# A change to a kernel

A Trainium2 kernel in raw Bass. Each change is traced through the code before it is run; then its result is given, and at the end why.

## The inputs

From the reference program:

~~~python
kernel_name = 'mk_gnn_preln_d4_gnn_r32_5a5eee'
~~~

The reference program's inputs, by name, type and shape:

~~~text
x: float32 [50000, 128]
src: int32 [50000]
dst: int32 [50000]
edge_weight: float32 [50000]
L0_gnn_W1: float32 [128, 128]
L0_gnn_b1: float32 [128]
L0_gnn_W2: float32 [128, 128]
L0_gnn_b2: float32 [128]
L1_gnn_W: float32 [128, 256]
L1_gnn_b: float32 [128]
L2_gnn_W_self1: float32 [128, 256]
L2_gnn_W_neigh1: float32 [128, 256]
L2_gnn_b1: float32 [256]
L2_gnn_W_self2: float32 [256, 128]
L2_gnn_W_neigh2: float32 [256, 128]
L2_gnn_b2: float32 [128]
L3_gnn_We1: float32 [257, 128]
L3_gnn_be1: float32 [128]
L3_gnn_We2: float32 [128, 128]
L3_gnn_be2: float32 [128]
L3_gnn_Wu1: float32 [256, 128]
L3_gnn_bu1: float32 [128]
L3_gnn_Wu2: float32 [128, 128]
L3_gnn_bu2: float32 [128]
L3_gnn_gamma: float32 [128]
L3_gnn_beta: float32 [128]
~~~

## The kernel

This version passes the check below. Parts that the changes do not touch are left out, as marked.

~~~python
from contextlib import ExitStack
import concourse.bass as bass
from concourse import mybir
F32 = mybir.dt.float32
F16 = mybir.dt.float16
I32 = mybir.dt.int32
ALU = mybir.AluOpType
ACT = mybir.ActivationFunctionType
ds = bass.ds
P = 128
NODES = 50000
EDGES = 50000
BLOCKS = 392
TILES = 392
NP = BLOCKS * P
PAD_NODE = NP - 1
FULL = NODES // P
REST = NODES - FULL * P
# ... lines 19 to 25 stand in the diff
Q4 = 4
BC = BLOCKS // Q4
GROUPS = BLOCKS // Q4
TURNS = GROUPS // 2
RING = 32
GC = 4
# ... lines 32 to 36 left out
class Chain:
    def __init__(self, eng, sem):
        self.eng, self.sem, self.done, self.i, self.k, self.per = eng, sem, 0, None, 0, 0
# ... lines 40 to 45 left out
    def link(self, ins):
        ins.then_inc(self.sem, 1)
        if self.i is None:
            self.done += 1
            self.eng.wait_ge(self.sem, self.done)
        else:
            self.k += 1
            self.eng.wait_ge(self.sem, self.i * self.per + (self.done - self.first * self.per + self.k))
def staggered(eng, parts, chain=None, links=0):
    most = max(lag for lag, _ in parts)
    first = max(1, (most + 3) // 2)
    for n in range(2 * first):
        for lag, do in parts:
            if n >= lag:
                do(*divmod(n - lag, 2))
    with eng.Fori(first, TURNS) as i:
        if chain:
            chain.turn(i, 2 * links, first)
        for b in range(2):
            for lag, do in parts:
                back, parity = divmod(b - lag, 2)
                do(i + back, parity)
        if chain:
            chain.over(TURNS)
    for n in range(GROUPS, GROUPS + most):
        for lag, do in parts:
            if n - lag < GROUPS:
                do(*divmod(n - lag, 2))
def program(nc, a, out):
    with ExitStack() as ctx, ExitStack() as early:
        def sb(name, shape, dt=F32):
            return ctx.enter_context(nc.sbuf_tensor(name, shape, dt))
        def tmp(name, shape, dt=F32):
            return early.enter_context(nc.sbuf_tensor(name, shape, dt))
        def sem(name):
            return ctx.enter_context(nc.semaphore(name))
# ... lines 82 to 92 left out
        deg_row = dram("deg_row", [BLOCKS, P])
# ... lines 94 to 96 left out
        def q(t):
            return t.rearrange("p (j d) -> p j d", j=Q4)
        def four(t):
            return t[:, :].rearrange("p (o d) -> p o d", o=1).broadcast_to([P, Q4, P])
        ident = sb("ident", [P, P])
# ... lines 102 to 105 left out
        nsr = sb("nsr", [P, BLOCKS]); ndr = sb("ndr", [P, BLOCKS]); rdr = sb("rdr", [P, BLOCKS])
# ... lines 107 to 111 left out
        w1 = sb("w1", [P, P]); w2 = sb("w2", [P, P]); wlT = sb("wlT", [P, 2, P])
# ... lines 113 to 122 left out
        XB = sb("XB", [P, 2, W4]); Z = sb("Z", [P, 2, W4]); HO = sb("HO", [P, 2, W4]); HT = sb("HT", [P, 2, W4])
        T1 = sb("T1", [P, 2, W4]); T2 = sb("T2", [P, 2, W4])
        MV = sb("MV", [P, 2, Q4, 2]); ST = sb("ST", [P, 2, Q4, 6]); SC = sb("SC", [P, 2, Q4]); BI = sb("BI", [P, 2, Q4]); SD = sb("SD", [P, 2, Q4]); epsc = sb("epsc", [P, 1])
        src_o = tmp("src_o", [P, TILES], I32); dst_o = tmp("dst_o", [P, TILES], I32); ew_o = tmp("ew_o", [P, TILES])
        iota_i = tmp("iota_i", [P, STEPS], I32); iota_h = tmp("iota_h", [P, BLOCKS], F16)
        upper = tmp("upper", [P, P]); upper_h = tmp("upper_h", [P, P], F16)
        lower_h = tmp("lower_h", [P, P], F16); ones_h = tmp("ones_h", [P, P], F16)
        part_i = tmp("part_i", [P, 1], I32); part_f = tmp("part_f", [P, 1])
        cut_i = tmp("cut_i", [P, TILES], I32)
# ... lines 132 to 138 stand in the diff
        pair_in = tmp("pair_in", [BC, Q4, 2]); rho = tmp("rho", [BC, Q4]); before = tmp("before", [BC, Q4])
        before_i = tmp("before_i", [BC, Q4], I32); first = tmp("first", [BC, Q4]); start = tmp("start", [BC, Q4])
        diag = tmp("diag", [BC, Q4, BC]); blk = tmp("blk", [BC, Q4])
        tri = tmp("tri", [BC, BLOCKS]); prec = tmp("prec", [BC, Q4, BLOCKS]); perm = tmp("perm", [BC, Q4, BLOCKS])
        dT = tmp("dT", [BC, 2, W4]); blkrep = tmp("blkrep", [BC, Q4, P]); nblk = tmp("nblk", [BC, Q4, P])
        dgT = tmp("dgT", [BC, W4])
# ... lines 145 to 151 left out
        posf = tmp("posf", [P, 2 * CH])
        pos_i = [tmp(f"pos_i{k}", [P, CH], I32) for k in range(2)]
        pack = [tmp(f"pack{k}", [P, CH, 4], I32) for k in range(2)]
        e_in = tmp("e_in", [BC, Q4, P * 4], I32); e_f = tmp("e_f", [BC, P]); e_dst = tmp("e_dst", [BC, Q4, P])
# ... lines 156 to 162 stand in the diff
        H = sb("H", [P, 2, 2, W4])
        ES = sb("ES", [P, 2, W4])
        RB = [w42[0:1, :, :, :].rearrange("p h k d -> p (h k d)"), w31[0:1, :, :].rearrange("p h d -> p (h d)")]
        pw = ctx.enter_context(nc.psum_tensor("pw", [P, 3 * W4], F32))
# ... lines 167 to 173 stand in the diff
        s_cd = sem("count_diag"); s_cr = sem("count_rows"); s_pr = sem("precedence"); s_ro = sem("rank_sums")
        s_pm = sem("permutation"); s_dt = sem("degrees_turned"); s_dd = sem("degrees_turned_read"); s_dp = sem("degrees_permuted")
        s_dg = sem("degree_rank_order"); s_dgt = sem("degree_rows"); s_dgc = sem("degree_rows_read"); s_dr = sem("degree_rows_stored")
        s_tabm = sem("table_products"); s_tabr = sem("table_reads"); s_ge = sem("table_masks")
        s_diag = sem("diag_made"); s_base = sem("rank_bases"); s_rk = sem("rank_onehots")
        s_rank = sem("rank_products"); s_rr = sem("rank_reads"); s_pack = pair("rows_packed")
        s_scat = pair("rows_placed"); s_el = sem("sorted_loaded"); s_ec = sem("sorted_cast")
        s_et = sem("sorted_turned"); s_er = sem("sorted_read"); s_sel = sem("tile_masks"); s_selm = sem("tile_products")
        s_rel = sem("walk_ready"); s_wt = sem("weights_turned"); s_ezero = sem("message_tail_zeroed"); s_tq = sem("message_steps_stored"); s_steps = sem("message_steps_loaded")
        tiles_ready = sem("tiles_ready"); win_done = sem("windows_done"); oh_ready = sem("onehots_ready")
        ev_dve = sem("carry_added"); ev_act = sem("sums_copied")
        chunk_in = [sem(f"chunk_gathered{k}") for k in range(RING // GC)]
        idx_own = sem("indices_copied")
        paced = sem("paced")
        link_v = sem("vector_link")
        s_var = sem("variances_made"); s_sd = sem("deviations_made"); s_pre = sem("rows_prepared"); s_ho = sem("rows_normed"); s_tr = sem("rows_turned"); s_ht = sem("turned_copied")
        s_mm = sem("products_made"); s_t1 = sem("table_copied"); s_t2 = sem("state_added")
        s_mma = sem("hidden_products"); s_hid = sem("hidden_made"); s_z6 = sem("updated_normed"); s_nrm = sem("updated_scaled"); s_fin = sem("output_made")
        s_es = sem("edges_summed"); s_gl = sem("messages_made")
# ... lines 193 to 202 stand in the diff
        def turns(d, w, i=0):
            return i * TURN[w][min(d, 6)] + TURNS * sum(TURN[w][:d])
        def need(eng, s, value):
            if not isinstance(value, int) or value > 0:
                eng.wait_ge(s, value)
        def settled(eng, d):
            for what, sems in (("st", st), ("sv", sv), ("sh", sh), ("sq", sq)):
                for k in range(2):
                    need(eng, sems[k], turns(d + 1, what))
# ... lines 212 to 220 left out
        def stand(eng):
            eng.sem_inc(paced, 1)
        @block.sync
        def _(sp):
# ... lines 225 to 251 left out
            for dst_, src_ in loads:
                sp.dma_start(dst_, src_, allow_slow_non_contiguous=True).then_inc(s_w, 16)
            sp.wait_ge(s_const, 3)
            sp.dma_start(e_d[TILES * P:(TILES + US) * P].rearrange("(t p) d -> p t d", p=P),
                         zero[:, :].rearrange("p (t d) -> p t d", t=1).broadcast_to([P, US, P])).then_inc(s_ezero, 16)
# ... lines 257 to 265 stand in the diff
                        sp.dma_start(q(XB[:, b, :])[:, 2 * h:2 * h + 2, :], x_rows[g][:, 2 * h:2 * h + 2, :]).then_inc(in_[b], 16)
                    return
                r0 = (GROUPS - 1) * W4
                sp.dma_start(q(XB[:, b, :])[:, 0:2, :], a["x"][r0:r0 + 2 * P].rearrange("(j p) d -> p j d", p=P)).then_inc(in_[b], 16)
                sp.dma_start(q(XB[:, b, :])[0:REST, 2, :], rest(0)).then_inc(in_[b], 16)
            def store0(i, b):
# ... lines 272 to 284 stand in the diff
            sp.sem_inc(s_tq, 1)
            def spots(g):
                return entries(sp, tab_s[0:1, ds(g * Q4, Q4)], Q4, (BLOCKS - 1) * P)
            def placed(d, table, buf, ready, done):
                def do(i, b):
                    g = 2 * i + b
                    sp.wait_ge(ready[0], g + (at(d, ready[1]) + 1))
                    stand(sp)
                    for j, r in enumerate(spots(g)):
                        sp.dma_start(table[ds(r, P), :], q(buf[:, b, :])[:, j, :]).then_inc(done[b], 16)
                return do
            def whole_rows(d, table, buf, ready, done):
                def do(i, b):
                    g = 2 * i + b
                    sp.wait_ge(ready[0], g + (at(d, ready[1]) + 1))
                    stand(sp)
                    sp.dma_start(table[g], buf[:, b, :]).then_inc(done[b], 16)
                return do
            def loaded(d, table, buf, free, done):
                def do(i, b):
                    g = 2 * i + b
                    need(sp, free[0], g + (at(d, free[1]) - 1))
                    stand(sp)
                    sp.dma_start(buf[:, b, :] if len(buf.shape) == 3 else buf[:, b, 0, :], table[g]).then_inc(done[b], 16)
# ... lines 309 to 364 left out
            def load6(i, b):
# ... lines 366 to 369 left out
                sp.dma_start(RB[b], deg_row.rearrange("(g j) p -> g (j p)", j=Q4)[ds(g, 1), :]).then_inc(in_[b], 16)
            def store6(i, b):
# ... lines 372 to 374 left out
                for j, r in enumerate(spots(g)):
                    if isinstance(g, int) and g == GROUPS - 1 and j >= 2:
                        part = slice((j - 2) * (REST // 2), (j - 1) * (REST // 2))
                        sp.dma_start(rest(6)[part], q(T2[:, b, :])[part, 2, :]).then_inc(st[b], 16)
                        continue
                    r = nc.s_assert_within(r, 0, (FULL - 1) * P, skip_runtime_bounds_check_because="the last two ranks are the last two blocks")
                    sp.dma_start(out[ds(r, P), :], q(T2[:, b, :])[:, j, :]).then_inc(st[b], 16)
            staggered(sp, [(0, store_edges), (5, load_edges), (LEADE + 2, load6), (LEADE + 6, store6), (LEADE + 4, late6)])
            for k in range(2):
                sp.wait_ge(st[k], turns(7, "st"))
        @block.gpsimd
        def _(pool):
            nc.gpsimd.memset(src_o[:], PAD_NODE).then_inc(s_pad, 1)
# ... lines 388 to 394 stand in the diff
            nc.gpsimd.iota(part_i[:], [[1, 1]], base=0, channel_multiplier=1).then_inc(s_const, 1)
            pool.wait_ge(s_const, 4)
            nc.gpsimd.affine_select(out=ident[:], in_=zero[:], compare_op=ALU.not_equal, fill=1.0, base=0,
# ... lines 398 to 406 stand in the diff
                    stand(pool)
                    for j in range(CH):
                        nc.gpsimd.indirect_dma_start(
                            out=edges, out_offset=bass.IndirectOffsetOnAxis(ap=pos_i[b][:, j:j + 1], axis=0),
                            in_=pack[b][:, j, :], in_offset=None).then_inc(s_scat[b], 16)
# ... lines 412 to 415 left out
            def lists(turn, h, both):
                col = turn * (16 * GC) + h * (8 * GC)
# ... lines 418 to 481 left out
        def _(act):
            def copy(dst_, src_):
                return nc.scalar.activation(dst_, src_, ACT.Copy)
# ... lines 485 to 498 stand in the diff
                    last.then_inc(s_ho, 1)
                return do
            def deviations(d, free):
                def do(i, b):
                    g = 2 * i + b
                    act.wait_ge(s_var, g + (at(d, "var") + 1))
                    need(act, free[0], g + free[1] - 1)
                    stand(act)
                    nc.scalar.activation(SD[:, b, :], MV[:, b, :, 1], ACT.Sqrt, bias=epsc[:, 0:1]).then_inc(s_sd, 1)
                return do
            def turned(d):
                def do(i, b):
                    g = 2 * i + b
                    act.wait_ge(s_tr, g + (at(d, "tr") + 1))
                    if d in (4, 6):
                        need(act, s_mma, g + (at(d, "mma") - 1))
                    elif d != 3:
                        need(act, s_mm, g + (at(d, "mm") - 1))
                    if d in (3, 5):
                        need(act, sh[b], turns(d, "sh", i))
                    stand(act)
                    copy(HT[:, b, :], pt[:, :]).then_inc(s_ht, 1)
                return do
            def product(d):
                def do(i, b):
                    g = 2 * i + b
                    act.wait_ge(s_mm, g + (at(d, "mm") + 1))
# ... lines 526 to 532 stand in the diff
                    copy(q(T1[:, b, :]), bank).then_inc(s_t1, 1)
                return do
            def sums(ph):
                def do(i, b):
                    w = 2 * i + b
                    spot = entries(act, tab_a12[0:1, ds(w, 1), 0:2].rearrange("o w k -> o (w k)"), 2, (AGR - 1) * W4)
                    act.wait_ge(win_done, w + (WINS * ph + 1))
                    need(act, s_pre, w + (at(ph + 1, "pre") - 1))
                    need(act, ev_act, w + WINS * ph)
                    stand(act)
# ... lines 543 to 549 stand in the diff
            staggered(act, [(2, normed(1, Z)), (0, sums(0)), (3, product(1)), (2, turned(1))])
            settled(act, 1)
            staggered(act, [(2, deviations(2, (s_pre, at(2, "pre")))), (2, normed(2, Z)), (0, sums(1)), (3, product(2)), (2, turned(2))])
            settled(act, 2)
            staggered(act, [(2, deviations(3, (s_pre, at(3, "pre")))), (2, normed(3, Z)), (0, sums(2)), (2, turned(3))])
            def hidden4(i, b):
# ... lines 556 to 560 left out
                nc.scalar.activation(H[:, b, 1, :], ps[5], ACT.Relu, bias=b1col[:, 1:2]).then_inc(s_hid, 1)
# ... lines 562 to 576 left out
            def normed6(i, b):
# ... lines 578 to 581 left out
                for j in range(Q4):
                    last = nc.scalar.activation(q(HO[:, b, :])[:, j, :], q(Z[:, b, :])[:, j, :], ACT.Identity,
                                                scale=SC[:, b, j:j + 1], bias=BI[:, b, j:j + 1])
# ... lines 585 to 588 left out
        def _(pe):
            mm = nc.tensor.matmul
            pe.wait_ge(s_cv, 4)
# ... lines 592 to 594 left out
            nc.tensor.transpose(ps[6][:, 2 * P:3 * P], we2[:, :], ident[:, :]).then_inc(s_wt, 1)
            pe.wait_ge(s_wt, 2)
            mm(ps[7][:, 0:P], we2T[:, :], wu1[:, 1, :], start=True, stop=True)
# ... lines 598 to 614 stand in the diff
            last.then_inc(s_dt, 1)
            pe.wait_ge(s_cd, 1)
            for c in range(Q4):
# ... lines 618 to 635 left out
            for k in range(Q4):
                last = mm(ps[2][:, 0:BLOCKS], blkrep[:, k, :], perm[:, k, :], start=(k == 0), stop=(k == Q4 - 1))
            last.then_inc(s_dp, 1)
            pe.wait_ge(s_dg, 1)
# ... lines 640 to 653 stand in the diff
                if kind >= 2:
                    pe.wait_ge(s_tabr, kind - 1)
                for c in range(Q4):
# ... lines 657 to 691 stand in the diff
                    pe.wait_ge(s_er, n - 1)
                nc.tensor.transpose(ps[n % 2][:, 0:BC], e_f[:, :], ident[0:BC, 0:BC]).then_inc(s_et, 1)
# ... lines 694 to 703 left out
            def walk(ph):
                if ph == 5:
                    pe.wait_ge(s_steps, 16)
                def do(i, b):
# ... lines 708 to 741 left out
            def out4(i, b):
# ... lines 743 to 746 left out
                for j in range(Q4):
                    half = ps[6 + j // 2][:, (j % 2) * 2 * P:(j % 2 + 1) * 2 * P]
# ... lines 749 to 772 left out
        def _(dve):
            v = nc.vector
            chain = Chain(dve, link_v)
# ... lines 776 to 780 left out
            dve.wait_ge(s_const, 6)
            v.tensor_copy(iota_f[:], iota_i[:]).then_inc(s_cv, 1)
            v.tensor_copy(iota_h[:], iota_i[:, 0:BLOCKS]).then_inc(s_cv, 1)
# ... lines 784 to 787 left out
            v.tensor_tensor(lower_h[:], ones_h[:], upper_h[:], ALU.subtract).then_inc(s_cv, 1)
            dve.wait_ge(s_cv, 3)
            dve.wait_ge(s_load, 96)
            for t, lo, hi in ((src_o, slo, shi), (dst_o, dlo, dhi)):
                link(v.tensor_scalar(cut_i[:], t[:], P - 1, None, ALU.bitwise_and))
# ... lines 793 to 798 stand in the diff
            v.tensor_copy(wlT[:, 0, :], ps[6][:, P:2 * P])
            v.tensor_copy(wlT[:, 1, :], ps[6][:, 0:P])
            v.tensor_copy(we2T[:, :], ps[6][:, 2 * P:3 * P]).then_inc(s_wt, 1)
            dve.wait_ge(s_wt, 3)
# ... lines 803 to 830 stand in the diff
            v.tensor_tensor(cntk[:, Q4 - 1:Q4], cnt[:, Q4 - 1:Q4], big[:, :], ALU.add)
            v.memset(pair_in[:, :, 0], 1.0)
# ... lines 833 to 845 left out
            dve.sem_inc(s_pr, 1)
# ... lines 847 to 865 left out
            v.tensor_copy(degr[:, :], ps[0][:, 0:BLOCKS]).then_inc(s_dg, 1)
            dve.wait_ge(s_dg, 1)
            v.tensor_scalar(ndr[:, :], degr[:, :], 1.0, None, ALU.max).then_inc(s_clamp, 1)
            link(v.tensor_scalar(dclamp[:, :], degr[:, :], 1.0, None, ALU.max))
            v.reciprocal(rdr[:, :], dclamp[:, :])
# ... lines 871 to 894 stand in the diff
                for c in range(Q4):
                    if n:
                        dve.wait_ge(s_tabm, n)
                    n += 1
                    col = (first if kind == 2 else start)[:, c:c + 1]
                    v.tensor_scalar(ge[:, 0:TABW[kind]], iota_f[0:BC, lo:lo + TABW[kind]], col, None, ALU.is_ge).then_inc(s_ge, 1)
# ... lines 901 to 907 left out
                dve.sem_inc(s_tabr, 1)
# ... lines 909 to 929 left out
            for k in range(3):
                link(v.tensor_scalar(gk[:, k, :], g_f[:, :], float(k), None, ALU.add))
                link(v.tensor_scalar(gw[:, k, :], gk[:, k, :], float(AGR), float(-AGR), ALU.is_ge, ALU.mult))
                link(v.tensor_tensor(gk[:, k, :], gk[:, k, :], gw[:, k, :], ALU.add))
# ... lines 934 to 947 stand in the diff
                    dve.wait_ge(s_sd, g + (at(d, "sd") + 1))
                    if d == 6:
                        need(dve, s_nrm, g - 1)
                    else:
                        need(dve, s_ho, g + (at(d, "ho") - 1))
                    link(v.reciprocal(SC[:, b, :], SD[:, b, :]))
                    if scale is not None:
# ... lines 955 to 967 stand in the diff
                part = slice(c * BC, (c + 1) * BC)
                if n:
# ... lines 970 to 977 left out
            for c in range(Q4):
                if c:
                    dve.wait_ge(s_selm, 2 * c - 1)
                v.tensor_scalar(sel[:, 0, :], t_bc[:, :], blk[:, c:c + 1], None, ALU.is_equal).then_inc(s_sel, 1)
                if c:
                    dve.wait_ge(s_selm, 2 * c)
                v.tensor_scalar(sel[:, 1, :], b_row[0:BC, :], rho[:, c:c + 1], None, ALU.is_equal).then_inc(s_sel, 1)
# ... lines 985 to 992 left out
            def onehots(ph):
                def do(i, b):
                    w = 2 * i + b
                    need(dve, win_done, w + (WINS * ph - 1))
                    lanes = lane[:, :].rearrange("p (o d) -> p o d", o=1).broadcast_to([P, US, P])
                    ids = dstrel[:, ds(w * US, US)].rearrange("p (s o) -> p s o", o=1).broadcast_to([P, US, P])
                    v.tensor_tensor(OH[:, b * US:(b + 1) * US, :], lanes, ids, ALU.is_equal).then_inc(oh_ready, 1)
                return do
            def carry(ph):
                def do(i, b):
                    w = 2 * i + b
                    spot = entries(dve, tab_a0[0:1, ds(w, 1)], 1, (AGR - 1) * W4)[0]
                    dve.wait_ge(win_done, w + (WINS * ph + 1))
                    need(dve, ev_act, w + WINS * ph)
                    need(dve, ev_dve, w + WINS * ph)
                    cell = AG[:, ds(spot, W4)]
                    v.tensor_tensor(cell, cell, ps[0], ALU.add).then_inc(ev_dve, 1)
# ... lines 1010 to 1024 left out
            def pre1(i, b):
# ... lines 1026 to 1028 left out
                scaled(i, b, ndr, lambda j: b1bc[:, :]).then_inc(s_pre, 1)
            settled(dve, 0)
            staggered(dve, [(2, carry(0)), (0, onehots(0)), (3, pre1)])
            def pre(d, col, bias):
                def do(i, b):
                    g = 2 * i + b
                    dve.wait_ge(in_[b], turns(d, "in", i) + TURN["in"][d])
                    if bias is not None:
                        link(v.tensor_tensor(q(XB[:, b, :]), q(XB[:, b, :]), four(bias), ALU.add))
                    summed(d - 1, g)
                    need(dve, s_ho, g + (at(d, "ho") - 1))
# ... lines 1040 to 1046 stand in the diff
                return bank.rearrange("p (j k d) -> p j k d", j=Q4, k=2)[:, :, 1, :]
            def added(d, other, done, what):
                def do(i, b):
                    g = 2 * i + b
                    dve.wait_ge(s_t1, g + (at(d, "t1") + 1))
                    need(dve, done[b], turns(d, what, i))
                    v.tensor_tensor(q(T2[:, b, :]), upper_half(d, b), other(b), ALU.add).then_inc(s_t2, 1)
# ... lines 1054 to 1077 left out
            def edges6(i, b):
                c = 2 * i + b
                dve.wait_ge(tiles_ready, c * GC + (TILES * 5 + GC))
# ... lines 1081 to 1085 left out
                v.tensor_tensor(q(ES[:, b, :]), q(ES[:, b, :]), M[:, (2 + b) * GC:(3 + b) * GC, :], ALU.add).then_inc(s_es, 1)
            def pre6(i, b):
# ... lines 1088 to 1090 left out
                v.tensor_copy(T1[:, b, :], held(i, b)).then_inc(s_pre, 1)
            def updated(i, b):
                g = 2 * i + b
# ... lines 1094 to 1100 stand in the diff
                link(v.tensor_tensor(q(XB[:, b, :]), q(XB[:, b, :]), four(bet), ALU.add))
                dve.wait_ge(s_nrm, g + 1)
                need(dve, st[b], turns(6, "st", i))
                link(v.tensor_tensor(q(T2[:, b, :]), q(HO[:, b, :]), four(gam), ALU.mult))
                v.tensor_tensor(T2[:, b, :], T2[:, b, :], XB[:, b, :], ALU.add).then_inc(s_fin, 1)
# ... lines 1106 to 1125 left out
~~~

## The check

Each version is built for the chip and then run in the instruction-level simulator with its race detector on. The run must end, and the outputs must be finite and agree with the reference within bounds. A version can fail by a data race, a semaphore race, a deadlock, NaN or inf, wrong values, a read of memory that it has not written, or a refusal by the build. The simulator fills memory that was never written with NaN and refuses most reads of bytes that still belong to an earlier tile.

## Change 1, to the kernel above

~~~diff
--- before.py
+++ after.py
@@ -19,7 +19,7 @@
 STEPS = TILES + BLOCKS
 US = 8
 WINS = STEPS // US
-CH = 7
+CH = 4
 CHUNKS = TILES // CH
 NLOADS = 24
 TABW = [512, STEPS - 512, TILES]
@@ -132,7 +132,10 @@
         slo = tmp("slo", [P, TILES]); shi = tmp("shi", [P, TILES])
         dlo = tmp("dlo", [P, TILES]); dhi = tmp("dhi", [P, TILES + 1])
         oh_lo = tmp("oh_lo", [P, 4, P], F16); oh_hi = tmp("oh_hi", [P, 4, BLOCKS], F16)
-        oh_bk = tmp("oh_bk", [P, CH, BLOCKS], F16)
+        sg_lo = tmp("sg_lo", [P, 4, P], F16); sg_hi = tmp("sg_hi", [P, 4, BLOCKS], F16)
+        steps_c = tmp("steps_c", [P, BLOCKS]); steps_d2 = tmp("steps_d2", [P, BLOCKS]); dmat = tmp("dmat", [P, P])
+        mvx = tmp("mvx", [P, BLOCKS, 2]); sdx = tmp("sdx", [P, BLOCKS]); scx = tmp("scx", [P, BLOCKS]); bix = tmp("bix", [P, BLOCKS])
+        oh_bk = tmp("oh_bk", [P, 2 * CH, BLOCKS], F16)
         junk = tmp("junk", [P, 2, BLOCKS])
         deg = tmp("deg", [P, BLOCKS]); dego = tmp("dego", [P, BLOCKS]); degr = tmp("degr", [P, BLOCKS]); dclamp = tmp("dclamp", [P, BLOCKS])
         cnt = tmp("cnt", [BC, Q4]); cntk = tmp("cntk", [BC, Q4]); big = tmp("big", [BC, 1])
@@ -156,7 +159,7 @@
         sel = tmp("sel", [BC, 2, STEPS])
         wl = tmp("wl", [P, 2 * P]); we2 = tmp("we2", [P, P]); we2T = tmp("we2T", [P, P]); be2col = tmp("be2col", [P, 1])
         ones = tmp("ones", [P, P]); zero = tmp("zero", [P, P])
-        iota_f = tmp("iota_f", [P, STEPS]); nsrc = tmp("nsrc", [P, BLOCKS]); mhalf = tmp("mhalf", [P, BLOCKS]); tab_q = tmp("tab_q", [1, WINS, 16], I32)
+        iota_f = tmp("iota_f", [P, STEPS]); nsrc = tmp("nsrc", [P, BLOCKS]); tab_q = tmp("tab_q", [1, WINS, 16], I32)
         early.close()
         AG = sb("AG", [P, AGR * W4])
         M = sb("M", [P, RING, P]); OH = sb("OH", [P, 2 * US, P])
@@ -167,7 +170,7 @@
         pt = ctx.enter_context(nc.psum_tensor("pt", [P, W4], F32))
         pm = ctx.enter_context(nc.psum_tensor("pm", [P, 4 * W4], F32))
         ps = [pw[:, 0:W4], pw[:, W4:2 * W4], pw[:, 2 * W4:3 * W4], pt[:, :]] + [pm[:, k * W4:(k + 1) * W4] for k in range(4)]
-        s_clamp = sem("degrees_clamped"); s_pow = sem("norms_made"); s_const = sem("consts_made"); s_cv = sem("consts_cast"); s_load = sem("edges_loaded")
+        s_clamp = sem("degrees_clamped"); s_pow = sem("roots_made"); s_norm = sem("norms_made"); s_sb = sem("sign_biases_made"); s_sg = sem("signs_made"); s_df = sem("steps_differenced"); s_const = sem("consts_made"); s_cv = sem("consts_cast"); s_load = sem("edges_loaded")
         s_pad = sem("padding_set"); s_w = sem("weights_loaded")
         s_oh = sem("hist_onehots"); s_hist = sem("hist_columns")
         s_deg = sem("degrees_read"); s_cnt = sem("block_counts")
@@ -193,10 +196,10 @@
         in_ = pair("rows_loaded"); late = pair("late_loaded")
         st = pair("table_stored"); sv = pair("state_stored"); sh = pair("turned_stored"); sq = pair("dst_stored")
         est = pair("messages_stored"); etl = pair("messages_loaded")
-        ONE = {"pre": [1] * 7, "var": [1, 0, 1, 1, 0, 1, 1], "sd": [1, 0, 1, 1, 0, 1, 1], "ho": [1, 1, 1, 1, 0, 1, 0], "tr": [1] * 7, "ht": [1] * 7,
+        ONE = {"pre": [0] + [1] * 6, "var": [1, 0, 1, 1, 0, 1, 1], "sd": [0, 0, 1, 1, 0, 1, 1], "ho": [1, 1, 1, 1, 0, 1, 0], "tr": [1] * 7, "ht": [1] * 7,
                "mm": [1, 1, 1, 0, 1, 1, 1], "t1": [1, 1, 1, 0, 1, 1, 0], "t2": [0, 0, 1, 0, 1, 1, 0],
                "mma": [0, 0, 0, 0, 1, 0, 1], "hid": [0, 0, 0, 0, 1, 0, 1]}
-        TURN = {"in": [32, 0, 64, 16, 16, 16, 32], "late": [0, 0, 0, 0, 16, 0, 16], "st": [16, 64, 64, 64, 64, 64, 64],
+        TURN = {"in": [64, 0, 64, 16, 16, 16, 32], "late": [0, 0, 0, 0, 16, 0, 16], "st": [16, 64, 64, 64, 64, 64, 64],
                 "sv": [0, 0, 16, 16, 16, 16, 0], "sh": [0, 0, 0, 16, 0, 16, 0], "sq": [0, 0, 0, 0, 0, 64, 0]}
         def at(d, w):
             return GROUPS * sum(ONE[w][:d])
@@ -257,9 +260,13 @@
             def rest(d):
                 return a["x"][FULL * P:NODES] if d < 6 else out[FULL * P:NODES]
             x_rows = a["x"][0:(GROUPS - 1) * W4].rearrange("(g j p) d -> g p j d", j=Q4, p=P)
-            def load0(i, b):
-                g = 2 * i + b
-                need(sp, s_ho, g - 1)
+            def rows_for(free):
+                def do(i, b):
+                    load0(i, b, free)
+                return do
+            def load0(i, b, free):
+                g = 2 * i + b
+                need(sp, free, g - 1)
                 stand(sp)
                 if not isinstance(g, int) or g < GROUPS - 1:
                     for h in range(2):
@@ -272,13 +279,14 @@
                 sp.wait_ge(s_t1, 2 * i + b + 1)
                 stand(sp)
                 sp.dma_start(rows(tabs[0], 2 * i + b), q(T1[:, b, :])).then_inc(st[b], 16)
+            staggered(sp, [(1, rows_for(s_var))])
+            sp.wait_ge(s_dgc, 1)
+            sp.dma_start(deg_row.rearrange("(k c) p -> c k p", k=Q4), q(dgT[:, :])).then_inc(s_dr, 16)
+            staggered(sp, [(3, store0), (1, rows_for(s_ho))])
             for k in range(2):
                 sp.wait_ge(s_scat[k], 16 * TILES // 2)
             for k in range(Q4):
                 sp.dma_start(e_in[:, k, :], edges.rearrange("(k t p) f -> k t (p f)", k=Q4, p=P)[k]).then_inc(s_el, 16)
-            sp.wait_ge(s_dgc, 1)
-            sp.dma_start(deg_row.rearrange("(k c) p -> c k p", k=Q4), q(dgT[:, :])).then_inc(s_dr, 16)
-            staggered(sp, [(1, load0), (3, store0)])
             sp.wait_ge(s_rel, 1)
             sp.dma_start(steps_d[:, :, :], tab_q[:, :, :]).then_inc(s_tq, 16)
             sp.wait_ge(s_tq, 16)
@@ -388,7 +396,6 @@
             nc.gpsimd.memset(dst_o[:], PAD_NODE).then_inc(s_pad, 1)
             nc.gpsimd.memset(ew_o[:], 0.0).then_inc(s_pad, 1)
             nc.gpsimd.memset(epsc[:], EPS)
-            nc.gpsimd.memset(mhalf[:], -0.5)
             nc.gpsimd.memset(ones[:], 1.0).then_inc(s_const, 1)
             nc.gpsimd.memset(zero[:], 0.0).then_inc(s_const, 1)
             nc.gpsimd.iota(iota_i[:], [[1, STEPS]], base=0, channel_multiplier=0).then_inc(s_const, 1)
@@ -398,9 +405,12 @@
                                     pattern=[[-1, P]], channel_multiplier=1).then_inc(s_const, 1)
             nc.gpsimd.affine_select(out=upper[:], in_=zero[:], compare_op=ALU.is_ge, fill=1.0, base=0,
                                     pattern=[[-1, P]], channel_multiplier=1).then_inc(s_const, 1)
-            pool.wait_ge(s_clamp, 1)
-            for t in (nsrc, nsr, ndr):
-                nc.gpsimd.tensor_tensor(t[:, :], t[:, :], mhalf[:, :], ALU.pow).then_inc(s_pow, 1)
+            pool.wait_ge(s_const, 6)
+            nc.gpsimd.affine_select(out=dmat[:], in_=ident[:], compare_op=ALU.not_equal, fill=-1.0, base=1,
+                                    pattern=[[-1, P]], channel_multiplier=1).then_inc(s_const, 1)
+            pool.wait_ge(s_const, 7)
+            nc.gpsimd.affine_select(out=dmat[:], in_=dmat[:], compare_op=ALU.not_equal, fill=1.0, base=1 - P,
+                                    pattern=[[-1, P]], channel_multiplier=1).then_inc(s_const, 1)
             with pool.Fori(0, CHUNKS // 2) as i:
                 for b in range(2):
                     pool.wait_ge(s_pack[b], i + 1)
@@ -485,14 +495,19 @@
             def normed(d, src_):
                 def do(i, b):
                     g = 2 * i + b
-                    act.wait_ge(s_pre, g + (at(d, "pre") + 1))
+                    if d == 0:
+                        act.wait_ge(in_[b], i * 32 + (TURNS * 32 + 32))
+                    else:
+                        act.wait_ge(s_pre, g + (at(d, "pre") + 1))
                     need(act, s_tr, g + (at(d, "tr") - 1))
                     if d == 3:
                         need(act, st[b], turns(3, "st", i))
                     stand(act)
                     for j in range(Q4):
                         cell = q(src_[:, b, :])[:, j, :]
-                        if d == 1:
+                        if d == 0:
+                            last = nc.scalar.activation(q(HO[:, b, :])[:, j, :], cell, ACT.Relu, bias=bix[:, ds(g * Q4 + j, 1)], scale=scx[:, ds(g * Q4 + j, 1)])
+                        elif d == 1:
                             last = nc.scalar.activation(q(HO[:, b, :])[:, j, :], cell, ACT.Relu, bias=0.0, scale=nsr[:, ds(g * Q4 + j, 1)])
                         else:
                             last = nc.scalar.activation(q(HO[:, b, :])[:, j, :], cell, ACT.Relu, bias=BI[:, b, j:j + 1], scale=SC[:, b, j:j + 1])
@@ -526,7 +541,7 @@
                     need(act, st[b], turns(d, "st", i))
                     stand(act)
                     if d < 2:
-                        bank = q(ps[4 + 2 * b])
+                        bank = q(ps[6 + b] if d == 0 else ps[4 + 2 * b])
                     else:
                         bank = pm[:, 2 * W4:4 * W4] if d == 4 else pm[:, 2 * b * W4:2 * (b + 1) * W4]
                         bank = bank.rearrange("p (j k d) -> p j k d", j=Q4, k=2)[:, :, 0, :]
@@ -543,7 +558,22 @@
                     copy(AG[:, ds(spot[0], W4)], ps[1])
                     copy(AG[:, ds(spot[1], W4)], ps[2]).then_inc(ev_act, 1)
                 return do
-            staggered(act, [(2, product(0)), (1, turned(0)), (0, deviations(0, (s_pre, 0))), (0, normed(0, XB))])
+            def signs(i, b):
+                g = 2 * i + b
+                for c in range(CH):
+                    col = g * CH + c
+                    need(act, s_hist, col - 3)
+                    stand(act)
+                    nc.scalar.activation(sg_lo[:, c, :], iota_f[:, 0:P], ACT.Sign, bias=slo[:, ds(col, 1)])
+                    nc.scalar.activation(sg_hi[:, c, :], iota_f[:, 0:BLOCKS], ACT.Sign, bias=shi[:, ds(col, 1)]).then_inc(s_sg, 1)
+            act.wait_ge(s_sb, 1)
+            staggered(act, [(0, signs)])
+            act.wait_ge(s_clamp, 1)
+            for t in (nsrc, nsr, ndr):
+                nc.scalar.activation(t[:, :], t[:, :], ACT.Sqrt)
+            nc.scalar.activation(sdx[:, :], mvx[:, :, 1], ACT.Sqrt, bias=epsc[:, 0:1]).then_inc(s_pow, 1)
+            act.wait_ge(s_norm, 1)
+            staggered(act, [(2, product(0)), (1, turned(0)), (0, normed(0, XB))])
             act.wait_ge(s_rel, 1)
             act.wait_ge(s_tq, 17)
             settled(act, 0)
@@ -598,17 +628,22 @@
             mm(ps[7][0:1, P:2 * P], be2col[:, :], wu1[:, 1, :], start=True, stop=True).then_inc(s_wt, 1)
             for k in range(2):
                 mm(ps[k][:, 0:BLOCKS], zero_h[:, 0:P], oh_bk[:, 0, :], start=True, stop=False, skip_group_check=True)
-            with pe.Fori(0, TILES // 2) as i:
-                for c in range(2):
-                    pe.wait_ge(s_oh, i * 2 + (c + 1))
-                    for k in range(2):
-                        last = mm(ps[k][:, 0:BLOCKS], oh_lo[:, 2 * c + k, :], oh_hi[:, 2 * c + k, :],
-                                  start=False, stop=False, skip_group_check=True)
-                    last.then_inc(s_hist, 1)
+            def counted(i, b):
+                g = 2 * i + b
+                for c in range(CH):
+                    pe.wait_ge(s_oh, g * CH + (c + 1))
+                    mm(ps[1][:, 0:BLOCKS], oh_lo[:, c, :], oh_hi[:, c, :], start=False, stop=False, skip_group_check=True)
+                    pe.wait_ge(s_sg, g * CH + (c + 1))
+                    mm(ps[0][:, 0:BLOCKS], sg_lo[:, c, :], sg_hi[:, c, :], start=False, stop=False, skip_group_check=True).then_inc(s_hist, 1)
+            staggered(pe, [(0, counted)])
+            pe.wait_ge(s_const, 8)
             pe.wait_ge(s_deg, 1)
+            mm(ps[5][:, 0:BLOCKS], dmat[:, :], steps_c[:, :], start=True, stop=True).then_inc(s_df, 1)
+            pe.wait_ge(s_deg, 2)
             for k in range(Q4):
                 last = mm(ps[2][0:BC, k:k + 1], deg[:, k * BC:(k + 1) * BC], ones[:, 0:1], start=True, stop=True)
             last.then_inc(s_cnt, 1)
+            pe.wait_ge(s_deg, 3)
             for t, (k, src_) in enumerate(((6, deg), (7, dego))):
                 for c in range(Q4):
                     last = nc.tensor.transpose(ps[k][0:BC, c * P:(c + 1) * P], src_[:, c * BC:(c + 1) * BC], ident[:, :])
@@ -640,14 +675,46 @@
             for c in range(Q4):
                 last = nc.tensor.transpose(ps[3][0:BC, c * P:(c + 1) * P], degr[:, c * BC:(c + 1) * BC], ident[:, :])
             last.then_inc(s_dgt, 1)
-            with pe.Fori(0, TILES // (2 * CH)) as i:
-                for c in range(2 * CH):
+            def ranked(i, b):
+                g = 2 * i + b
+                for k in range(CH):
+                    c = b * CH + k
                     bank = ps[4 + c % 2][:, 0:BLOCKS]
-                    pe.wait_ge(s_rk, i * 2 * CH + (c + 1))
-                    pe.wait_ge(s_rr, i * 2 * CH + (c + 1))
-                    mm(bank, ones_h[:, :], oh_bk[:, (c - 1) % CH, :], start=False, stop=False, skip_group_check=True)
-                    mm(bank, lower_h[:, :], oh_bk[:, (c - 2) % CH, :], start=False, stop=False, skip_group_check=True)
-                    mm(bank, upper_h[:, :], oh_bk[:, c % CH, :], start=False, stop=False, skip_group_check=True).then_inc(s_rank, 1)
+                    pe.wait_ge(s_rk, g * CH + (k + 1))
+                    pe.wait_ge(s_rr, g * CH + (k + 1))
+                    mm(bank, ones_h[:, :], oh_bk[:, (c - 1) % (2 * CH), :], start=False, stop=False, skip_group_check=True)
+                    mm(bank, lower_h[:, :], oh_bk[:, (c - 2) % (2 * CH), :], start=False, stop=False, skip_group_check=True)
+                    mm(bank, upper_h[:, :], oh_bk[:, c, :], start=False, stop=False, skip_group_check=True).then_inc(s_rank, 1)
+            def turn_rows(d, src_):
+                def do(i, b):
+                    g = 2 * i + b
+                    if d in (4, 6):
+                        pe.wait_ge(s_pre, g + (at(d, "pre") + 1))
+                    else:
+                        pe.wait_ge(s_ho, g + (at(d, "ho") + 1))
+                    need(pe, s_ht, g + at(d, "ht"))
+                    for j in range(Q4):
+                        last = nc.tensor.transpose(q(pt[:, :])[:, j, :], q(src_[:, b, :])[:, j, :], ident[:, :])
+                    last.then_inc(s_tr, 1)
+                return do
+            def products(d, w):
+                def do(i, b):
+                    g = 2 * i + b
+                    pe.wait_ge(s_ht, g + (at(d, "ht") + 1))
+                    need(pe, s_t1, g + (at(d, "t1") - 1))
+                    if d in (2, 5):
+                        need(pe, s_t2, g + (at(d, "t2") - 1))
+                    for j in range(Q4):
+                        lhs = q(HT[:, b, :])[:, j, :]
+                        if d < 2:
+                            last = mm(q(ps[6 + b] if d == 0 else ps[4 + 2 * b])[:, j, :], lhs, w, start=True, stop=True)
+                        else:
+                            half = ps[4 + 2 * b + j // 2][:, (j % 2) * 2 * P:(j % 2 + 1) * 2 * P]
+                            last = mm(half, lhs, w, start=True, stop=True)
+                    last.then_inc(s_mm, 1)
+                return do
+            staggered(pe, [(0, ranked), (2, products(0, w1[:, :])), (1, turn_rows(0, HO))])
+            pe.wait_ge(s_t1, GROUPS)
             n = 0
             for kind in range(3):
                 w = TABW[kind]
@@ -657,35 +724,6 @@
                     pe.wait_ge(s_ge, n + 1)
                     n += 1
                     mm(ps[6 + kind % 2][:, 0:w], ones[0:BC, :], ge[:, 0:w], start=(c == 0), stop=(c == Q4 - 1)).then_inc(s_tabm, 1)
-            def turn_rows(d, src_):
-                def do(i, b):
-                    g = 2 * i + b
-                    if d in (4, 6):
-                        pe.wait_ge(s_pre, g + (at(d, "pre") + 1))
-                    else:
-                        pe.wait_ge(s_ho, g + (at(d, "ho") + 1))
-                    need(pe, s_ht, g + at(d, "ht"))
-                    for j in range(Q4):
-                        last = nc.tensor.transpose(q(pt[:, :])[:, j, :], q(src_[:, b, :])[:, j, :], ident[:, :])
-                    last.then_inc(s_tr, 1)
-                return do
-            def products(d, w):
-                def do(i, b):
-                    g = 2 * i + b
-                    pe.wait_ge(s_ht, g + (at(d, "ht") + 1))
-                    need(pe, s_t1, g + (at(d, "t1") - 1))
-                    if d in (2, 5):
-                        need(pe, s_t2, g + (at(d, "t2") - 1))
-                    for j in range(Q4):
-                        lhs = q(HT[:, b, :])[:, j, :]
-                        if d < 2:
-                            last = mm(q(ps[4 + 2 * b])[:, j, :], lhs, w, start=True, stop=True)
-                        else:
-                            half = ps[4 + 2 * b + j // 2][:, (j % 2) * 2 * P:(j % 2 + 1) * 2 * P]
-                            last = mm(half, lhs, w, start=True, stop=True)
-                    last.then_inc(s_mm, 1)
-                return do
-            staggered(pe, [(0, turn_rows(0, HO)), (1, products(0, w1[:, :]))])
             for n in range(3 * Q4):
                 pe.wait_ge(s_ec, n + 1)
                 if n >= 2:
@@ -793,6 +831,9 @@
                 link(v.tensor_copy(lo[:], cut_i[:]))
                 link(v.tensor_scalar(cut_i[:], t[:], 7, None, ALU.logical_shift_right))
                 link(v.tensor_copy(hi[:, 0:TILES], cut_i[:]))
+            v.tensor_scalar(slo[:], slo[:], -1.0, 0.5, ALU.mult, ALU.add)
+            link(v.tensor_scalar(shi[:], shi[:], -1.0, 0.5, ALU.mult, ALU.add))
+            dve.sem_inc(s_sb, 1)
             dve.wait_ge(s_w, 16 * (NLOADS - 1))
             dve.sem_inc(s_cv, 1)
             dve.wait_ge(s_wt, 1)
@@ -803,28 +844,42 @@
             v.tensor_copy(wm[:, :], ps[7][:, 0:P])
             v.tensor_copy(cm[:, :], ps[7][0:1, P:2 * P])
             link(v.tensor_copy(lane[:, :], iota_f[:, 0:P]))
-            def hist_column(i, c, wait):
-                if wait is not None:
-                    dve.wait_ge(s_hist, wait)
-                col = i * 2 + c
-                for k, (lo, hi) in enumerate(((slo, shi), (dlo, dhi))):
-                    v.tensor_scalar(oh_lo[:, 2 * c + k, :], iota_h[:, 0:P], lo[:, ds(col, 1)], None, ALU.is_equal)
-                    last = v.tensor_scalar(oh_hi[:, 2 * c + k, :], iota_h[:, :], hi[:, ds(col, 1)], None, ALU.is_equal)
-                last.then_inc(s_oh, 1)
-            hist_column(0, 0, None)
-            hist_column(0, 1, None)
-            with dve.Fori(1, TILES // 2) as i:
-                for c in range(2):
-                    hist_column(i, c, i * 2 + (c - 1))
+            def spread(d, b, src_, into=None):
+                for j in range(Q4):
+                    last = v.bn_stats(ST[:, b, j, :], q(src_)[:, j, :])
+                link(last)
+                stand(dve)
+                for j in range(Q4):
+                    last = v.bn_aggr(MV[:, b, j, :] if into is None else into[j], ST[:, b, j, :])
+                return last
+            def hist(i, b):
+                g = 2 * i + b
+                for c in range(CH):
+                    col = g * CH + c
+                    need(dve, s_hist, col - 3)
+                    v.tensor_scalar(oh_lo[:, c, :], iota_h[:, 0:P], dlo[:, ds(col, 1)], None, ALU.is_equal)
+                    v.tensor_scalar(oh_hi[:, c, :], iota_h[:, :], dhi[:, ds(col, 1)], None, ALU.is_equal).then_inc(s_oh, 1)
+            def pre0(i, b):
+                g = 2 * i + b
+                dve.wait_ge(in_[b], i * 32 + 32)
+                link(spread(0, b, XB[:, b, :]))
+                v.tensor_copy(mvx[:, ds(g * Q4, Q4), :], MV[:, b, :, :]).then_inc(s_var, 1)
+            staggered(dve, [(0, hist), (1, pre0)], chain, 2)
             dve.wait_ge(s_hist, TILES)
-            v.tensor_copy(dego[:, :], ps[0][:, 0:BLOCKS])
+            v.tensor_copy(steps_c[:, :], ps[0][:, 0:BLOCKS]).then_inc(s_deg, 1)
             v.tensor_copy(deg[:, :], ps[1][:, 0:BLOCKS]).then_inc(s_deg, 1)
-            dve.wait_ge(s_deg, 1)
-            v.tensor_scalar(nsrc[:, :], dego[:, :], 1.0, None, ALU.max)
+            dve.wait_ge(s_deg, 2)
             for k in range(Q4):
                 v.tensor_scalar(blk[:, k:k + 1], part_f[0:BC, :], float(k * BC), None, ALU.add)
             link(v.tensor_scalar(big[:, :], part_f[0:BC, :], float((Q4 - 1) * BC + 1 - FULL), 0.0, ALU.add, ALU.max))
             link(v.tensor_scalar(big[:, :], big[:, :], float(1 << 20), None, ALU.mult))
+            dve.wait_ge(s_df, 1)
+            link(v.tensor_copy(steps_d2[:, :], ps[5][:, 0:BLOCKS]))
+            v.tensor_tensor(dego[:, 1:BLOCKS], steps_d2[:, 1:BLOCKS], steps_d2[:, 0:BLOCKS - 1], ALU.subtract)
+            link(v.tensor_tensor(dego[:, 0:1], steps_d2[:, 0:1], steps_d2[:, BLOCKS - 1:BLOCKS], ALU.add))
+            link(v.tensor_scalar(dego[:, :], dego[:, :], 0.25, None, ALU.mult))
+            dve.sem_inc(s_deg, 1)
+            v.tensor_scalar(nsrc[:, :], dego[:, :], 1.0, None, ALU.max)
             dve.wait_ge(s_cnt, 1)
             link(v.tensor_copy(cnt[:, :], ps[2][0:BC, 0:Q4]))
             v.tensor_copy(cntk[:, 0:Q4 - 1], cnt[:, 0:Q4 - 1])
@@ -871,24 +926,33 @@
             dve.wait_ge(s_dgt, 1)
             v.tensor_copy(dgT[:, :], ps[3][0:BC, :]).then_inc(s_dgc, 1)
             def rank_onehot(col, c):
-                v.tensor_scalar(oh_bk[:, c % CH, :], iota_h[:, :], dhi[:, ds(col, 1)], None, ALU.is_equal).then_inc(s_rk, 1)
+                v.tensor_scalar(oh_bk[:, c % (2 * CH), :], iota_h[:, :], dhi[:, ds(col, 1)], None, ALU.is_equal).then_inc(s_rk, 1)
             dve.wait_ge(s_base, 1)
             rank_onehot(0, 0)
             dve.sem_inc(s_rr, 2)
-            with dve.Fori(0, TILES // (2 * CH)) as i:
-                for c in range(2 * CH):
-                    b = c // CH
-                    rank_onehot(i * 2 * CH + (c + 1), c + 1)
-                    dve.wait_ge(s_rank, i * 2 * CH + (c + 1))
-                    v.tensor_tensor_reduce(junk[:, c % 2, :], ps[4 + c % 2][:, 0:BLOCKS], oh_bk[:, c % CH, :], 1.0, 0.0,
+            dve.wait_ge(s_pow, 1)
+            link(v.reciprocal(nsrc[:, :], nsrc[:, :]))
+            v.reciprocal(nsr[:, :], nsr[:, :])
+            v.reciprocal(ndr[:, :], ndr[:, :])
+            link(v.reciprocal(scx[:, :], sdx[:, :]))
+            link(v.tensor_tensor(scx[:, :], scx[:, :], nsrc[:, :], ALU.mult))
+            link(v.scalar_tensor_tensor(bix[:, :], mvx[:, :, 0], -1.0, scx[:, :], ALU.mult, ALU.mult))
+            dve.sem_inc(s_norm, 1)
+            def rank(i, b):
+                g = 2 * i + b
+                for k in range(CH):
+                    c = b * CH + k
+                    rank_onehot(g * CH + (k + 1), c + 1)
+                    dve.wait_ge(s_rank, g * CH + (k + 1))
+                    v.tensor_tensor_reduce(junk[:, c % 2, :], ps[4 + c % 2][:, 0:BLOCKS], oh_bk[:, c, :], 1.0, 0.0,
                                            ALU.mult, ALU.add, posf[:, c:c + 1]).then_inc(s_rr, 1)
-                    if c % CH == CH - 1:
-                        dve.wait_ge(s_rr, i * 2 * CH + (c + 1 + 2))
-                        dve.wait_ge(s_scat[b], i * (16 * CH))
-                        stand(dve)
-                        for f, t in enumerate((src_o[:, :], dst_o[:, :], ew_o[:, :].bitcast(I32))):
-                            v.tensor_copy(pack[b][:, :, f], t[:, ds(i * 2 * CH + b * CH, CH)])
-                        v.tensor_copy(pos_i[b][:, :], posf[:, b * CH:(b + 1) * CH]).then_inc(s_pack[b], 1)
+                dve.wait_ge(s_rr, g * CH + (CH + 2))
+                need(dve, s_scat[b], i * (16 * CH))
+                stand(dve)
+                for f, t in enumerate((src_o[:, :], dst_o[:, :], ew_o[:, :].bitcast(I32))):
+                    v.tensor_copy(pack[b][:, :, f], t[:, ds(g * CH, CH)])
+                v.tensor_copy(pos_i[b][:, :], posf[:, b * CH:(b + 1) * CH]).then_inc(s_pack[b], 1)
+            staggered(dve, [(0, rank)])
             n = 0
             for kind in range(3):
                 lo = 512 * kind if kind < 2 else 0
@@ -934,14 +998,6 @@
             v.tensor_scalar(tab_a0[:, 0:WINS], gk[:, 0, :], float(W4), None, ALU.mult)
             for k in range(2):
                 v.tensor_scalar(tab_a12[:, :, k], gk[:, 1 + k, :], float(W4), None, ALU.mult)
-            def spread(d, b, src_):
-                for j in range(Q4):
-                    last = v.bn_stats(ST[:, b, j, :], q(src_[:, b, :])[:, j, :])
-                link(last)
-                stand(dve)
-                for j in range(Q4):
-                    last = v.bn_aggr(MV[:, b, j, :], ST[:, b, j, :])
-                last.then_inc(s_var, 1)
             def coefficients(d, done, scale=None):
                 def do(i, b):
                     g = 2 * i + b
@@ -955,13 +1011,6 @@
                         link(v.tensor_tensor(SC[:, b, :], SC[:, b, :], scale[:, ds(g * Q4, Q4)], ALU.mult))
                     v.scalar_tensor_tensor(BI[:, b, :], MV[:, b, :, 0], -1.0, SC[:, b, :], ALU.mult, ALU.mult).then_inc(done, 1)
                 return do
-            def pre0(i, b):
-                g = 2 * i + b
-                dve.wait_ge(in_[b], turns(0, "in", i) + 32)
-                need(dve, s_pre, g - 1)
-                spread(0, b, XB)
-            dve.wait_ge(s_pow, 3)
-            staggered(dve, [(1, coefficients(0, s_pre, nsrc)), (0, pre0)], chain, 3)
             dve.wait_ge(s_el, 64)
             for n in range(3 * Q4):
                 k, c = divmod(n, Q4)
@@ -1040,7 +1089,7 @@
                     if d in (3, 5):
                         need(dve, sv[b], turns(d, "sv", i))
                     link(scaled(i, b, col, lambda j: q(XB[:, b, :])[:, j, :]))
-                    spread(d, b, Z)
+                    spread(d, b, Z[:, b, :]).then_inc(s_var, 1)
                 return do
             def upper_half(d, b):
                 bank = pm[:, 2 * W4:4 * W4] if d == 4 else pm[:, 2 * b * W4:2 * (b + 1) * W4]
@@ -1094,7 +1143,7 @@
                 dve.wait_ge(s_mm, g + (at(6, "mm") + 1))
                 need(dve, s_nrm, g - 1)
                 link(v.tensor_tensor(q(Z[:, b, :]), q(ps[5]), four(bu2bc), ALU.add))
-                spread(6, b, Z)
+                spread(6, b, Z[:, b, :]).then_inc(s_var, 1)
             def final(i, b):
                 g = 2 * i + b
                 dve.wait_ge(late[b], turns(6, "late", i) + 16)
~~~

### Trace

1. Hunks in order.
- `CH` 7→4, so `CHUNKS` = 98.
- New tmps: `sg_lo`, `sg_hi`, `steps_c`, `steps_d2`, `dmat`, `mvx`, `sdx`, `scx`, `bix`. `oh_bk` gets 8 slots and `mhalf` goes.
- New semaphores `s_norm`, `s_sb`, `s_sg`, `s_df`; `s_pow` is renamed.
- `ONE["pre"][0]` and `ONE["sd"][0]` become 0; `TURN["in"][0]` becomes 64.
- SP loads x twice, and the `deg_row` store sits between the passes.
- Pool: the pow ops go; `dmat` is built, with `s_const` reaching 8.
- ACT: `normed(0)` uses `scx`/`bix`; product 0 reads `ps[6 + b]`; `signs` and the Sqrts are new.
- PE: `counted`, a difference product into `ps[5]`, and `ranked` merged with layer 0.
- DVE: biases, `hist`+`pre0`, differences, reciprocals, `rank`; the old `pre0` goes.

2. Does the sign histogram equal the one-hot one? `slo` becomes 0.5−lo, so Sign gives +1 for p ≥ lo and −1 otherwise. Adjacent rows differ by 2 exactly at p = lo. Row 127 is always +1, so row 0 plus row 127 is 2 only for lo = 0. `dmat` starts as identity. Its first select has 1+p−j = 0, putting −1 at p = j−1. Its second has p−j = 127, putting +1 at (127,0). With `lhsT.T @ rhs` that is the required difference. Columns repeat it, with column 391 added for block 0, and 0.25 removes 2·2. Sums stay at or below 50176 in magnitude, exact in fp32. Values hold.

3. Histogram slots: `need(..., s_hist, col - 3)` on DVE and ACT. For col 4 the wait is 1, so column 0's products are done before slot 0 is rewritten; for col 391 it is 388. PE waits `s_oh` and `s_sg` at col+1, and `s_hist` rides on the second matmul; the Trainium skill states that matmuls complete in program order. ACT starts after `s_sb`, raised after a link, so `slo`, `shi` and the earlier `iota_f` are written. `ps[0]` and `ps[1]` keep their zero seed.

4. Is there a cycle around `s_deg`? DVE raises 1 and 2 and waits `s_df`. PE waits `s_const` 8 and `s_deg` 1, raises `s_df`, takes 2, makes the counts and waits for 3. DVE copies `ps[5]`, finishes `dego` under links and raises 3, then waits `s_cnt`. No cycle. `ps[5]` is copied under a link before `s_deg` 3, so later PE work on that bank comes after the read.

5. First x pass. Groups 0 and 1 load freely; group 2 needs `s_var` ≥ 1, raised after `pre0(0)`'s linked statistics. `in_[b]` grows 32 per group, the last group included (rows 0:2, then REST), and DVE waits `i * 32 + 32`: 32 for i = 0, 1568 for i = 48. In group 97, part 3 and the rows beyond 80 keep group 95's finite data. `pre0` makes two links and `staggered` is passed 2, so four per turn agree.

6. Could the second pass overwrite `XB` while `pre0(97)` still reads it? `load0(0)` and `load0(1)` have no effective `s_ho` wait. The line ahead is `sp.wait_ge(s_dgc, 1)`, incremented by DVE after the whole statistics loop, whose reads were linked. That closes it. ACT then waits 1568+32 and onward to 3136, which agrees with the new 64 per turn for later layers. Group 2 waits `s_ho` ≥ 1, the normed read of group 0.

7. Norms. ACT takes `s_clamp`, which follows `mvx` in DVE order, and roots in place; `epsc` was set by Pool ahead of constants DVE had waited for. DVE waits `s_pow` 1, inverts, links `nsrc` and `scx` before use, links `bix`, then raises `s_norm`. ACT waits on it before `normed(0)`. Sqrt followed by a VectorE reciprocal is the path the Trainium skill's ScalarE page recommends for rsqrt. The formula −mean·scale is the former one, in the original node order on both sides.

8. Rank ring. `c` runs 0 to 7, modulo 8. Step 0 reads slots 7 and 6 of `oh_bk`, which no one-hot has filled. Their clearing stands in left-out lines; the seed product also reads slot 0 early, so a clear exists, and nothing printed limits it to seven slots. Writing slot (c+1)%8 replaces step c−7, last read by PE at step c−5, while DVE has already waited for step c−1. `s_rr` begins at 2: step n waits n+1, meaning reduces through n−2, the same bank's previous reader. `dhi` column 392 is within its 393.

9. Chunks. `pack[b]` at turn i waits `s_scat[b]` ≥ 64i, and four scatters of 16 give 64. The total is 49·64 = 3136 = `16 * TILES // 2`. `posf` is copied after `s_rr` reaches g·4+6, all four reduces. Pool's loop runs 49 turns.

10. Banks in the merged loop: rank in 4 and 5, transposes in `pt` (3), products in 6 and 7. DVE read `ps[3]` for `dgT` before `s_norm`, which reaches PE through `s_ho`. `ps[6 + b]` is reused at g after `s_t1` ≥ g−1, the copy of g−2. Before the tables take 6 and 7, PE waits `s_t1` ≥ 98. No two engines meet in a bank.

11. Does the merged loop hang? In trip n, PE does rank n, products n−2, rows n−1; ACT does product n−2, turned n−1, normed n. Products n−2 need turned n−2, from ACT trip n−1; rows n−1 need normed n−1, the same trip. ACT normed n needs load n, issued by SP in trip n+1 after store n−2, which needs product n−2, earlier in that ACT trip. For n = 10: product 8, turned 9, normed 10, with load 10 after store 8. Drains follow the same order. Rank depends on DVE, PE and Pool's scatters, not on SP; the `e_in` loads now come after both.

12. Counts and space. s_pre no longer rises in layer 0, matching its 0; `s_sd` likewise; `s_var` still rises 98. Both printed later `spread` calls now add `.then_inc(s_var, 1)` themselves. Tmp growth is about 14.7 KB per partition; the total cannot be formed, since `AGR` and other tensors are left out. Operands are legal: Sign writes fp16 in SBUF, Pool touches only SBUF, and 392 fp32 columns fit a bank.

13. Weighing: no fault was found. The riskiest new access is the second load into `XB`, closed by `sp.wait_ge(s_dgc, 1)`. The remaining doubt is the left-out clearing of `oh_bk` and the space total. The forecast is that the version passes.

Verdict before the run: it passes the check (chance of passing: 81 in 100).

### Result

The version passed the check.

## Why change 1 passed

A near version failed with a data race:

~~~text
RaceCondition: Single-core race (core 0)
READ(dmat) without proper synchronization with prior op WRITE(dmat) which is Pool instruction #17, but this READ is only synchronized with Pool instructions through #15.
Prior Instruction I-3644 :  PL TensorScalarAffineSelect out=[dt.float32@dmat_set:[[128, 128], [1, 128]]] in=[R[Pool_val_1065353216_3645], dt.float32@dmat_set:[[128, 128], [1, 128]]] base=-127 pattern=[[-1, 128]] channel_multiplier=1 compare_op=AluOpType.not_equal fill_value=nan  update:S[consts_made]++1
[cut]
~~~

From that version to this one:

~~~diff
--- before.py
+++ after.py
@@ -637,4 +637,5 @@
                     mm(ps[0][:, 0:BLOCKS], sg_lo[:, c, :], sg_hi[:, c, :], start=False, stop=False, skip_group_check=True).then_inc(s_hist, 1)
             staggered(pe, [(0, counted)])
+            pe.wait_ge(s_const, 8)
             pe.wait_ge(s_deg, 1)
             mm(ps[5][:, 0:BLOCKS], dmat[:, :], steps_c[:, :], start=True, stop=True).then_inc(s_df, 1)
~~~

The version holds where the new matrix passes from Pool to TensorE. Pool makes `dmat` with two `affine_select` instructions. The first waits `pool.wait_ge(s_const, 6)`, the second `pool.wait_ge(s_const, 7)`, and their increments take `s_const` to 7 and 8. PE then runs `pe.wait_ge(s_const, 8)` before `mm(ps[5][:, 0:BLOCKS], dmat[:, :], ...)`.

The near version lacks only that line. Its message names a READ of `dmat` against Pool instruction #17, the select with `base=-127`, and says the READ is synchronized only through #15. The base is `1 - P`, so #17 is the second select, which fills the corner entry for row 0.

The other printed waits do not cover it. `pe.wait_ge(s_deg, 1)` follows DVE's `steps_c` copy, and the printed DVE wait on this counter is `dve.wait_ge(s_const, 6)`, two short of 8.

The deciding rule comes from the message and the Trainium skill: engines run in parallel and are ordered only through semaphores. The long histogram loop before the product is no order. On a chip a late Pool could leave `dmat` unfinished at the read; not run.

The trace in hindsight. No step closed the `dmat` hand-over as a race. Step 2 checked its values, and step 4 recorded "PE waits `s_const` 8" only while looking for a cycle; step 13 put the risk in `XB`.

Step 7 is false: "Sqrt followed by a VectorE reciprocal is the path" recommended. The page gives the reverse order, VectorE's reciprocal followed by a Sqrt ACTIVATE. The two agree in exact arithmetic.

Step 11's "not on SP" is also too strong: in PE's order rank n stands after rows n−2, which wait on `s_ho` and so, through ACT's `in_` wait, on SP's loads. This makes no cycle.

Step 8 (clearing of `oh_bk`) and step 12 (space) rested on left-out lines; the pass settles both for the build and simulator. The recounted numbers hold, among them 3136 for `in_` and for the scatters, and about 14.7 KB of growth.

To carry over. When a change has Pool build a constant in several instructions for a matmul, check that PE's wait counts the last of them; a wait that another engine made for an earlier count does not cover it.
